# A change to a kernel

A Trainium2 kernel in Tile for eight cores. Each change is traced through the code before it is run; then its result is given, and at the end why.

## The inputs

From the reference program:

~~~python
kernel_name = 'mk_xattn_ffn_d1_seqx_r4_ef2cb3'
~~~

The reference program's inputs, by name, type and shape, before any split over the cores:

~~~text
x: bfloat16 [16, 256, 512]
fside_S2_0: bfloat16 [256]
ctx_2048: bfloat16 [16, 256, 512]
L0_xattn_k: bfloat16 [32, 512]
L0_ffn_gate_w: bfloat16 [64, 512]
L0_ffn_gate_up_proj: bfloat16 [64, 512, 384]
L0_ffn_down_proj: bfloat16 [64, 192, 512]
L0_ffn_shared_gate_w: bfloat16 [384, 512]
L0_ffn_shared_up_w: bfloat16 [384, 512]
L0_ffn_shared_down_w: bfloat16 [512, 384]
~~~

## The kernel

This version passes the check below.

~~~python
import concourse.bass as bass
from concourse import mybir
from concourse.masks import make_identity
F16 = mybir.dt.float16
BF = mybir.dt.bfloat16
F32 = mybir.dt.float32
I32 = mybir.dt.int32
U32 = mybir.dt.uint32
ALU = mybir.AluOpType
ACT = mybir.ActivationFunctionType
AX = mybir.AxisListType
MESH = ("core_a", "core_b", "hbm")
NB, NH, NI, L, P = 16, 4, 8, 512, 128
EPS = 1e-5
def input_shard_spec():
    return {
        "x": (None, MESH, None),
        "ctx_2048": (None, MESH, None),
        "fside_S2_0": (MESH,),
        "L0_xattn_k": (MESH, None),
        "L0_ffn_gate_up_proj": (MESH, None, None),
        "L0_ffn_down_proj": (MESH, None, None),
    }
def kernel(tc, ins, outs):
    nc = tc.nc
    out = outs[0]
    G8 = [list(range(8))]
    x_d, c_d, k_d, sk_d = ins["x"], ins["ctx_2048"], ins["L0_xattn_k"], ins["fside_S2_0"]
    gw_d = ins["L0_ffn_gate_w"]
    gu_d, dn_d = ins["L0_ffn_gate_up_proj"], ins["L0_ffn_down_proj"]
    sg_d, su_d, sd_d = ins["L0_ffn_shared_gate_w"], ins["L0_ffn_shared_up_w"], ins["L0_ffn_shared_down_w"]
    kp = nc.dram_tensor("kpad", [NH, 640], BF)
    agd = nc.dram_tensor("agd", [8, NH, P, L], F16)
    rsi = nc.dram_tensor("rsi", [4096 + 128, L], BF)
    from contextlib import ExitStack
    def rev(ap):
        return ap[:, ::-1]
    with ExitStack() as es:
        cst = es.enter_context(tc.sbuf_pool(name="cst", bufs=1))
        wk = es.enter_context(tc.sbuf_pool(name="wk", bufs=2))
        yp = es.enter_context(tc.sbuf_pool(name="yp", bufs=3))
        ps = es.enter_context(tc.psum_pool(name="ps", bufs=1))
        def pst(shape, dt, tag, bufs):
            return ps.tile(shape, dt, name=tag, tag=tag, bufs=bufs)
        zk = cst.tile([NH, 128], BF, name="zk")
        nc.gpsimd.memset(zk[:], 0.0)
        nc.gpsimd.dma_start(out=kp[:, 0:128], in_=zk[:])
        nc.scalar.dma_start(out=kp[:, 128:640], in_=k_d[:, :])
        x_sb = cst.tile([P, NH, L], BF, name="x_sb")
        c_sb = cst.tile([P, NH, L], BF, name="c_sb")
        T = cst.tile([P, NH, L], BF, name="T")
        kap = kp[:, :]
        skb = cst.tile([P, 32], BF, name="skb")
        gw = cst.tile([64, L], BF, name="gw")
        sgw = cst.tile([P, 3, L], BF, name="sgw")
        suw = cst.tile([P, 3, L], BF, name="suw")
        sdw = cst.tile([P, 4, 384], BF, name="sdw")
        wgu = cst.tile([P, 8, 4, 384], BF, name="wgu", tag="big")
        wdn = cst.tile([96, 8, 2, L], BF, name="wdn")
        for h in range(NH):
            nc.sync.dma_start(out=x_sb[:, h, :], in_=x_d[:, h * NI:(h + 1) * NI, :].rearrange("b i l -> i b l"))
            nc.sync.dma_start(out=c_sb[:, h, :], in_=c_d[:, h * NI:(h + 1) * NI, :].rearrange("b i l -> i b l"))
            if h == 0:
                nc.scalar.dma_start(out=T[:], in_=bass.AP(kap.tensor, 1, [[1, P], [640, NH], [1, L]]))
                nc.sync.dma_start(out=skb[:], in_=sk_d[:].unsqueeze(0).to_broadcast([P, 32]))
        nc.sync.dma_start(out=gw[:], in_=gw_d[:, :])
        nc.sync.dma_start(out=sgw[:], in_=sg_d[:, :].rearrange("(a p) f -> p a f", p=P))
        nc.sync.dma_start(out=suw[:], in_=su_d[:, :].rearrange("(a p) f -> p a f", p=P))
        nc.sync.dma_start(out=sdw[:], in_=sd_d[:, :].rearrange("(a p) f -> p a f", p=P))
        for e in range(8):
            nc.sync.dma_start(out=wgu[:, e], in_=gu_d[e].rearrange("(a p) f -> p a f", p=P))
            nc.sync.dma_start(out=wdn[:, e], in_=dn_d[e].rearrange("(a p) f -> p a f", p=96))
        zt = cst.tile([P, 4, L], BF, name="zt")
        nc.vector.memset(zt[:], 0.0)
        for q in range(8):
            nc.sync.dma_start(out=rsi[q * 512:(q + 1) * 512, :].rearrange("(p a) f -> p a f", a=4), in_=zt[:])
        idh = cst.tile([P, P], F16, name="idh")
        idb = cst.tile([P, P], BF, name="idb")
        make_identity(nc, idh[:])
        make_identity(nc, idb[:])
        E = cst.tile([P, NB], F16, name="E")
        with nc.allow_low_precision(reason="0/1 entries"):
            nc.vector.tensor_reduce(out=E[:], in_=idh[:].rearrange("p (i b) -> p b i", b=NB), axis=AX.X, op=ALU.add)
        Sel = cst.tile([P, 8 * 144], F16, name="Sel")
        nc.gpsimd.memset(Sel[:], 0.0)
        nc.vector.tensor_copy(Sel[:].rearrange("p (j x) -> p j x", x=144)[:, :, 0:NB], E[:].unsqueeze(1).to_broadcast([P, NI, NB]))
        Mi = cst.tile([P, NI], F32, name="Mi")
        nc.vector.tensor_reduce(out=Mi[:], in_=idh[:].rearrange("p (i b) -> p i b", b=NB), axis=AX.X, op=ALU.add)
        skm = cst.tile([P, NH, NI], F32, name="skm")
        nc.vector.tensor_tensor(out=skm[:], in0=skb[:].rearrange("p (h i) -> p h i", i=NI), in1=Mi[:].unsqueeze(1).to_broadcast([P, NH, NI]), op=ALU.mult)
        skp = cst.tile([P, NH], F32, name="skp")
        nc.vector.tensor_reduce(out=skp[:], in_=skm[:], axis=AX.X, op=ALU.add)
        Bo = cst.tile([P, NH, P], F16, name="Bo")
        for h in range(NH):
            nc.gpsimd.tensor_scalar(out=Bo[:, h, :].rearrange("p (j b) -> p j b", b=NB), in0=E[:].unsqueeze(1).to_broadcast([P, NI, NB]), scalar1=skp[:, h:h + 1], scalar2=None, op0=ALU.mult)
        U = cst.tile([P, P], BF, name="U")
        nc.gpsimd.memset(U[:], 1.0)
        nc.gpsimd.affine_select(out=U[:], in_=U[:], pattern=[[1, P]], compare_op=ALU.is_gt, fill=0.0, base=0, channel_multiplier=-1)
        io_s = cst.tile([P, P], F16, name="io_s")
        nc.gpsimd.iota(io_s[:], pattern=[[1, P]], base=0, channel_multiplier=0, allow_small_or_imprecise_dtypes=True)
        io_t = cst.tile([P, 32], F32, name="io_t")
        nc.gpsimd.iota(io_t[:], pattern=[[1, 32]], base=0, channel_multiplier=0, allow_small_or_imprecise_dtypes=True)
        io_p = cst.tile([P, 1], F32, name="io_p")
        nc.gpsimd.iota(io_p[:], pattern=[[1, 1]], base=0, channel_multiplier=1, allow_small_or_imprecise_dtypes=True)
        dump_p = cst.tile([P, 1], F32, name="dump_p")
        nc.gpsimd.iota(dump_p[:], pattern=[[1, 1]], base=4096, channel_multiplier=1, allow_small_or_imprecise_dtypes=True)
        pi = cst.tile([P, 1], I32, name="pi")
        nc.gpsimd.iota(pi[:], pattern=[[1, 1]], base=0, channel_multiplier=1)
        pr = cst.tile([P, 2], I32, name="pr")
        nc.vector.tensor_scalar(out=pr[:, 0:1], in0=pi[:], scalar1=7, scalar2=9, op0=ALU.bitwise_and, op1=ALU.logical_shift_left)
        nc.vector.tensor_scalar(out=pr[:, 1:2], in0=pi[:], scalar1=3, scalar2=None, op0=ALU.logical_shift_right)
        prf = cst.tile([P, 2], F32, name="prf")
        nc.vector.tensor_copy(prf[:], pr[:])
        rst = cst.tile([P, 8, 32], F16, name="rst")
        nc.vector.memset(rst[:], 1.0)
        nc.vector.memset(rst[:, :, 0:1], 0.0)
        RH = cst.tile([P, 8, 36], F16, name="RH")
        for e in range(8):
            nc.vector.tensor_copy(RH[:, e, 33:35], prf[:])
        nc.vector.memset(RH[:, :, 35:36], 1.0)
        mhalf = cst.tile([P, 1], F32, name="mhalf")
        nc.gpsimd.memset(mhalf[:], -0.5)
        gwT = cst.tile([P, 4, 64], BF, name="gwT")
        tp = pst([P, 4, 64], BF, "tp", 1)
        for f in range(4):
            nc.tensor.transpose(tp[:, f, :], gw[:, f * P:(f + 1) * P], idb[0:64, 0:64])
        nc.vector.tensor_copy(gwT[:], tp[:])
        WT_g = cst.tile([P, 4, 384], BF, name="WT_g")
        WT_u = cst.tile([P, 4, 384], BF, name="WT_u")
        WT_d = cst.tile([P, 3, L], BF, name="WT_d")
        def weight_T(k):
            src, dst, n, a = ((sgw, WT_g, 4, k), (suw, WT_u, 4, k - 3), (sdw, WT_d, 3, k - 6))[0 if k < 3 else 1 if k < 6 else 2]
            t = pst([P, n, P], BF, "tp", 1)
            for f in range(n):
                nc.tensor.transpose(t[:, f, :], src[:, a, f * P:(f + 1) * P], idb[:])
            nc.scalar.copy(dst[:, :, a * P:(a + 1) * P], t[:])
        xnT = cst.tile([P, 4, NH, P], F16, name="xnT")
        x2b = cst.tile([P, NH, L], BF, name="x2b")
        S = cst.tile([64, NB, NH, NI], BF, name="S")
        RT = cst.tile([P, 8, 32], BF, name="RT")
        rs_x = cst.tile([P, NH], F32, name="rs_x")
        mv_x = cst.tile([P, NH, 2], F32, name="mv_x")
        hid = cst.tile([P, 3, NH * P], F16, name="hid")
        vs, crs, ws, vcT, css, accs, xns, lgs, mxs, nms, exs, sms, rss, mvs, wts = ({} for _ in range(15))
        kvs, ys, yes, ycs = {}, {}, {}, {}
        def stats_x(h):
            st = wk.tile([P, 6], F32, name="stx")
            nc.vector.bn_stats(out=st[:], in_=x_sb[:, h, :])
            nc.vector.bn_aggr(out=mv_x[:, h, :], in_=st[:])
            nc.vector.tensor_scalar(out=rs_x[:, h:h + 1], in0=mv_x[:, h, 1:2], scalar1=EPS, scalar2=None, op0=ALU.add)
            nc.gpsimd.tensor_tensor(out=rs_x[:, h:h + 1], in0=rs_x[:, h:h + 1], in1=mhalf[:], op=ALU.pow)
        def prep(h):
            crs[h] = wk.tile([P, L], F16, name="cr")
            nc.gpsimd.tensor_copy(crs[h][:], c_sb[:, h, ::-1])
            vs[h] = wk.tile([P, L], F16, name="v")
            nc.vector.tensor_scalar(out=vs[h][:], in0=x_sb[:, h, ::-1], scalar1=mv_x[:, h, 0:1], scalar2=rs_x[:, h:h + 1], op0=ALU.subtract, op1=ALU.mult)
        def prep_w(h):
            ws[h] = wk.tile([P, L], F16, name="w_")
            nc.gpsimd.tensor_tensor(out=ws[h][:], in0=vs[h][:], in1=crs[h][:], op=ALU.mult)
        def prep_T(h):
            t = pst([P, 8, P], F16, "tp", 1)
            for m in range(4):
                nc.tensor.transpose(t[:, m, :], vs[h][:, (3 - m) * P:(4 - m) * P], idh[:])
            for m in range(4):
                nc.tensor.transpose(t[:, 4 + m, :], crs[h][:, (3 - m) * P:(4 - m) * P], idh[:])
            vcT[h] = wk.tile([P, 8, P], F16, name="vcT")
            nc.scalar.copy(vcT[h][:], t[:])
        def kv(s):
            h, g = divmod(s, 4)
            kvs[s] = yp.tile([P, 4, 2, P], F16, name="KV", bufs=4)
            for jj in range(2):
                j = g * 2 + jj
                va = vcT[h][:, 0:4, :].rearrange("p m (i b) -> p m i b", b=NB)
                ca = vcT[h][:, 4:8, j * 16:(j + 1) * 16].unsqueeze(2).to_broadcast([P, 4, NI, NB])
                nc.vector.tensor_tensor(out=kvs[s][:, :, jj, :].rearrange("p m (i b) -> p m i b", b=NB), in0=va, in1=ca, op=ALU.mult)
        def Y(s):
            h, g = divmod(s, 4)
            y = ys[s] = pst([P, 2, L], F32, "y", 2)
            for jj in range(2):
                for m in range(4):
                    nc.tensor.matmul(y[:, jj, m * P:], lhsT=kvs[s][:, m, jj, :], rhs=T[:, h, 0:L - m * P], start=(m == 0), stop=(m == 3), skip_group_check=True)
        def YE(s):
            yes[s] = yp.tile([P, 2, L], F16, name="ye")
            nc.scalar.copy(yes[s][:], ys[s][:])
        def YC(s):
            h, g = divmod(s, 4)
            ycs[s] = yp.tile([P, 2, L], F16, name="yc")
            nc.vector.tensor_tensor(out=ycs[s][:], in0=yes[s][:], in1=c_sb[:, h, :].unsqueeze(1).to_broadcast([P, 2, L]), op=ALU.mult)
        def SL(s):
            h, g = divmod(s, 4)
            if g == 0:
                accs[h] = pst([P, L], F32, "acc", 2)
                nc.tensor.matmul(accs[h][:], lhsT=idb[:], rhs=x_sb[:, h, :], start=True, stop=False)
            if g == 3:
                nc.tensor.matmul(accs[h][:], lhsT=idh[:], rhs=css[h][:], start=False, stop=False)
            for jj in range(2):
                j = g * 2 + jj
                nc.tensor.matmul(accs[h][:], lhsT=Sel[:, j * P:(j + 1) * P], rhs=ycs[s][:, jj, :], start=False, stop=(j == 7))
        def SP(h):
            sp_ = pst([P, L], F32, "sm", 1)
            nc.tensor.matmul(sp_[:], lhsT=Bo[:, h, :], rhs=ws[h][:], start=True, stop=True)
            lgs["sp"] = sp_
        def CS(h):
            css[h] = wk.tile([P, L], F16, name="cs")
            nc.vector.tensor_tensor(out=css[h][:], in0=lgs["sp"][:, ::-1], in1=c_sb[:, h, :], op=ALU.mult)
        def ln_a(h):
            st = wk.tile([P, 6], F32, name="bst")
            mvs[h] = wk.tile([P, 2], F32, name="bmv")
            rss[h] = wk.tile([P, 1], F32, name="brs")
            nc.vector.bn_stats(out=st[:], in_=accs[h][:])
            nc.vector.bn_aggr(out=mvs[h][:], in_=st[:])
            nc.vector.tensor_scalar(out=rss[h][:], in0=mvs[h][:, 1:2], scalar1=EPS, scalar2=None, op0=ALU.add)
            nc.gpsimd.tensor_tensor(out=rss[h][:], in0=rss[h][:], in1=mhalf[:], op=ALU.pow)
        n_ag = [0]
        def ln_b(h, cc):
            nb = wk.tile([P, 1], F32, name="nb")
            nc.vector.scalar_tensor_tensor(out=nb[:], in0=mvs[h][:, 0:1], scalar=-1.0, in1=rss[h][:], op0=ALU.mult, op1=ALU.mult)
            xns[h] = wk.tile([P, L], F16, name="xn")
            nc.scalar.activation(out=xns[h][:], in_=accs[h][:], func=ACT.Identity, bias=nb[:], scale=rss[h][:])
            n_ag[0] += cc.remote_dma_broadcast_einops(agd[:, h, :, :], xns[h][:], remote_sem=sem_ag, repeat="R p l -> S R p l")
            nc.scalar.copy(x2b[:, h, :], accs[h][:])
        def g_T(h):
            t3 = pst([P, 4, P], F16, "tp", 1)
            for m in range(4):
                nc.tensor.transpose(t3[:, m, :], xns[h][:, m * P:(m + 1) * P], idh[:])
            nc.scalar.copy(xnT[:, :, h, :], t3[:])
        def g_lg(h):
            lg = lgs[h] = pst([P, 64], F32, "sm", 1)
            for f in range(4):
                nc.tensor.matmul(lg[:], lhsT=xnT[:, f, h, :], rhs=gwT[:, f, :], start=(f == 0), stop=(f == 3))
            mxs[h] = wk.tile([P, 8], F32, name="mx")
            nc.vector.max(out=mxs[h][:], in_=lg[:])
            nms[h] = wk.tile([P, 1], F32, name="nm")
            nc.vector.tensor_scalar(out=nms[h][:], in0=mxs[h][:, 0:1], scalar1=-1.0, scalar2=None, op0=ALU.mult)
        def g_ex(h):
            exs[h] = wk.tile([P, 64], F32, name="ex")
            sms[h] = wk.tile([P, 1], F32, name="smx")
            nc.scalar.activation(out=exs[h][:], in_=lgs[h][:], func=ACT.Exp, bias=nms[h][:], scale=1.0, accum_out=sms[h][:])
        def g_wt(h):
            rc = wk.tile([P, 1], F32, name="rc")
            nc.vector.reciprocal(rc[:], sms[h][:])
            nc.vector.tensor_scalar(out=exs[h][:], in0=exs[h][:], scalar1=rc[:], scalar2=1e-30, op0=ALU.mult, op1=ALU.max)
            wts[h] = wk.tile([P, 64], BF, name="wt")
            nc.vector.scalar_tensor_tensor(out=wts[h][:], in0=lgs[h][:], scalar=mxs[h][:, 5:6], in1=exs[h][:], op0=ALU.is_ge, op1=ALU.mult)
        def g_S(h):
            t4 = pst([64, P], BF, "sm", 1)
            nc.tensor.transpose(t4[:], wts[h][:], idb[:])
            nc.vector.tensor_copy(S[:, :, h, :].rearrange("e b j -> e j b"), t4[:].rearrange("e (j b) -> e j b", b=NB))
        def sh_mm(dst, W, a, lo, hi):
            for f in range(4):
                nc.tensor.matmul(dst[:, lo:hi], lhsT=W[:, f, a * P:(a + 1) * P], rhs=xnT[:, f].rearrange("p h t -> p (h t)")[:, lo:hi], start=(f == 0), stop=(f == 3))
        with tc.collective(replica_groups=G8, shared_outs=[agd[:], RT[:]], sems=2) as cc:
            sem_ag, sem_rt = cc.sems
            with tc.manual_schedule(engines={mybir.EngineType.PE, mybir.EngineType.DVE, mybir.EngineType.Activation, mybir.EngineType.Pool}):
                stats_x(0)
                prep(0)
                prep_T(0)
                kv(0)
                stats_x(1)
                kv(1)
                prep_w(0)
                for s in range(16):
                    h, g = divmod(s, 4)
                    Y(s)
                    YE(s)
                    if s >= 2:
                        SL(s - 2)
                    if g == 0:
                        if h >= 1:
                            CS(h - 1)
                        if s >= 1:
                            YC(s - 1)
                        if h >= 2:
                            g_lg(h - 2)
                        if h + 1 < NH:
                            prep(h + 1)
                        if s + 2 < 16:
                            kv(s + 2)
                        if h >= 2:
                            g_ex(h - 2)
                        if h >= 1:
                            weight_T(2 * h - 2)
                    elif g == 1:
                        YC(s - 1)
                        if h >= 2:
                            g_wt(h - 2)
                        if h + 1 < NH:
                            prep_T(h + 1)
                            prep_w(h + 1)
                        if s + 2 < 16:
                            kv(s + 2)
                        if h < 2:
                            stats_x(h + 2)
                    elif g == 2:
                        if h >= 1:
                            ln_a(h - 1)
                        YC(s - 1)
                        if s + 2 < 16:
                            kv(s + 2)
                        if h >= 1:
                            ln_b(h - 1, cc)
                        if h >= 2:
                            g_S(h - 2)
                        if h >= 1:
                            weight_T(2 * h - 1)
                    else:
                        YC(s - 1)
                        if s + 2 < 16:
                            kv(s + 2)
                        if h >= 1:
                            g_T(h - 1)
                        SP(h)
                CS(3)
                YC(15)
                SL(14)
                SL(15)
                g_lg(2)
                g_ex(2)
                ln_a(3)
                g_wt(2)
                g_S(2)
                ln_b(3, cc)
                weight_T(6)
                weight_T(7)
                gu_p = pst([P, 2, L], F32, "y", 2)
                sh_mm(gu_p[:, 0, :], WT_g, 0, 0, 384)
                g_T(3)
                g_lg(3)
                sh_mm(gu_p[:, 1, :], WT_u, 0, 0, 384)
                g_ex(3)
                g_wt(3)
                g_S(3)
            n_rt = cc.remote_dma_broadcast_einops(RT[:], S[:].rearrange("e b h j -> e b (h j)"), remote_sem=sem_rt,
                                                  rearrange="R (S a) b t -> S (b R) a t")
            cc.wait_inc(sem_rt, n_rt, acquire=[RT[:]])
            cc.wait_inc(sem_ag, n_ag[0], acquire=[agd[:]])
        M = cst.tile([P, 8, 32], F16, name="M")
        nc.vector.tensor_scalar(out=M[:], in0=RT[:], scalar1=0.0, scalar2=None, op0=ALU.is_gt)
        C = cst.tile([P, 8, 32], F16, name="C")
        nc.vector.tensor_tensor_scan(out=C[:].rearrange("p e t -> p (e t)"), data0=rst[:].rearrange("p e t -> p (e t)"),
                                     data1=M[:].rearrange("p e t -> p (e t)"), initial=0.0, op0=ALU.mult, op1=ALU.add)
        tot = cst.tile([P, 8], BF, name="tot")
        nc.vector.tensor_copy(tot[:], C[:, :, 31])
        nc.vector.tensor_copy(RH[:, :, 0:32], C[:])
        bp = pst([P, 8], F32, "sm", 1)
        nc.tensor.matmul(bp[:], lhsT=U[:], rhs=tot[:], start=True, stop=True)
        bs = cst.tile([P, 8], F32, name="bs")
        nc.vector.tensor_copy(bs[:], bp[:])
        en = cst.tile([P, 8], F32, name="en")
        nc.vector.tensor_tensor(out=en[:], in0=bs[:], in1=tot[:], op=ALU.add)
        nc.vector.tensor_scalar(out=RH[:, :, 32], in0=bs[:], scalar1=128.0, scalar2=None, op0=ALU.min)
        oh = cst.tile([P, 8, P], F16, name="oh")
        oa = cst.tile([P, 8, P], F16, name="oa")
        Gp = pst([P, 8, 36], F32, "acc", 2)
        Wp = pst([P, 8, 32], F32, "acc", 2)
        for e in range(8):
            nc.vector.tensor_scalar(out=oa[:, e, :], in0=io_s[:], scalar1=bs[:, e:e + 1], scalar2=None, op0=ALU.is_ge)
            nc.vector.scalar_tensor_tensor(out=oh[:, e, :], in0=io_s[:], scalar=en[:, e:e + 1], in1=oa[:, e, :], op0=ALU.is_lt, op1=ALU.mult)
            nc.tensor.matmul(Gp[:, e, :], lhsT=oh[:, e, :], rhs=RH[:, e, :], start=True, stop=True)
            nc.tensor.matmul(Wp[:, e, :], lhsT=oh[:, e, :], rhs=RT[:, e, :], start=True, stop=True)
        Gs = cst.tile([P, 8, 4], F32, name="Gs")
        nc.vector.tensor_copy(Gs[:], Gp[:, :, 32:36])
        r0 = cst.tile([P, 8], F32, name="r0")
        nc.vector.tensor_scalar(out=r0[:], in0=Gs[:, :, 0], scalar1=-1.0, scalar2=io_p[:], op0=ALU.mult, op1=ALU.add)
        cm = cst.tile([P, 8, 32], F32, name="cm")
        nc.vector.tensor_tensor(out=cm[:], in0=Gp[:, :, 0:32], in1=r0[:].unsqueeze(2).to_broadcast([P, 8, 32]), op=ALU.is_le)
        u_ = cst.tile([P, 8], F32, name="u_")
        nc.vector.tensor_reduce(out=u_[:], in_=cm[:], axis=AX.X, op=ALU.add)
        row = cst.tile([P, 8], F32, name="row")
        nc.vector.scalar_tensor_tensor(out=row[:], in0=u_[:], scalar=16.0, in1=Gs[:, :, 1], op0=ALU.mult, op1=ALU.add)
        nc.vector.tensor_tensor(out=row[:], in0=row[:], in1=Gs[:, :, 2], op=ALU.add)
        gi = cst.tile([P, 8], I32, name="gi")
        nc.vector.tensor_copy(gi[:], row[:])
        sr = cst.tile([P, 8], F32, name="sr")
        nc.vector.scalar_tensor_tensor(out=sr[:], in0=row[:], scalar=dump_p[:], in1=Gs[:, :, 3], op0=ALU.subtract, op1=ALU.mult)
        si = cst.tile([P, 8], I32, name="si")
        nc.vector.tensor_scalar(out=si[:], in0=sr[:], scalar1=dump_p[:], scalar2=None, op0=ALU.add)
        eq = cst.tile([P, 8, 32], F32, name="eq")
        nc.vector.tensor_tensor(out=eq[:], in0=io_t[:].unsqueeze(1).to_broadcast([P, 8, 32]), in1=u_[:].unsqueeze(2).to_broadcast([P, 8, 32]), op=ALU.is_equal)
        nc.vector.tensor_tensor(out=eq[:], in0=Wp[:], in1=eq[:], op=ALU.mult)
        ww = cst.tile([P, 8], F32, name="ww")
        nc.vector.tensor_reduce(out=ww[:], in_=eq[:], axis=AX.X, op=ALU.add)
        giu, siu = gi[:].bitcast(U32), si[:].bitcast(U32)
        agf = agd[:].rearrange("r h p l -> (r h p) l")
        gx = cst.tile([P, 8, L], F16, name="gx")
        for e in range(8):
            nc.gpsimd.indirect_dma_start(out=gx[:, e, :], out_offset=None, in_=agf,
                                         in_offset=bass.IndirectOffsetOnAxis(ap=giu[:, e:e + 1], axis=0))
        weight_T(8)
        weight_T(9)
        for a in range(3):
            if a > 0:
                gu_p = pst([P, 2, L], F32, "y", 2)
                sh_mm(gu_p[:, 0, :], WT_g, a, 0, 512)
                sh_mm(gu_p[:, 1, :], WT_u, a, 0, 512)
            else:
                sh_mm(gu_p[:, 0, :], WT_g, a, 384, 512)
                sh_mm(gu_p[:, 1, :], WT_u, a, 384, 512)
            sg = wk.tile([P, 512], F16, name="sg")
            nc.scalar.activation(out=sg[:], in_=gu_p[:, 0, :], func=ACT.Silu)
            nc.vector.tensor_tensor(out=hid[:, a, :], in0=gu_p[:, 1, :], in1=sg[:], op=ALU.mult)
        base_o = cst.tile([P, NH, L], F32, name="base_o", tag="Td")
        for h in range(NH):
            o = pst([P, L], F32, "y", 2)
            for a in range(3):
                nc.tensor.matmul(o[:], lhsT=hid[:, a, h * P:(h + 1) * P], rhs=WT_d[:, a, :], start=(a == 0), stop=False)
            nc.tensor.matmul(o[:], lhsT=idb[:], rhs=x2b[:, h, :], start=False, stop=True)
            nc.scalar.copy(base_o[:, h, :], o[:])
        for e in range(8):
            t = pst([P, 4, P], F16, "tp", 1)
            for f in range(4):
                nc.tensor.transpose(t[:, f, :], gx[:, e, f * P:(f + 1) * P], idh[:])
            gxT = wk.tile([P, 4, P], F16, name="gxT")
            nc.vector.tensor_copy(gxT[:], t[:])
            gu = pst([96, 4, P], F32, "y", 2)
            for a in range(4):
                for f in range(4):
                    nc.tensor.matmul(gu[:, a, :], lhsT=wgu[:, e, f, a * 96:(a + 1) * 96], rhs=gxT[:, f, :], start=(f == 0), stop=(f == 3))
            sl = wk.tile([96, 2, P], F16, name="sl")
            nc.scalar.activation(out=sl[:], in_=gu[:, 0:2, :], func=ACT.Silu)
            hd = wk.tile([96, 2, P], F16, name="hd")
            nc.vector.tensor_tensor(out=hd[:], in0=gu[:, 2:4, :], in1=sl[:], op=ALU.mult)
            eo = pst([P, L], F32, "y", 2)
            for a in range(2):
                nc.tensor.matmul(eo[:], lhsT=hd[:, a, :], rhs=wdn[:, e, a, :], start=(a == 0), stop=(a == 1))
            eb = yp.tile([P, L], BF, name="eb")
            nc.scalar.activation(out=eb[:], in_=eo[:], func=ACT.Copy, scale=ww[:, e:e + 1])
            nc.gpsimd.indirect_dma_start(out=rsi[:, :], out_offset=bass.IndirectOffsetOnAxis(ap=siu[:, e:e + 1], axis=0),
                                         in_=eb[:], in_offset=None, compute_op=ALU.add)
        rout = cst.tile([P, NH, L], BF, name="rout")
        with tc.collective(replica_groups=G8, shared_outs=[rout[:]], shared_ins=[rsi[:]], sems=1) as cc:
            (s1,) = cc.sems
            n1 = cc.remote_dma_broadcast_einops(rout[:], rsi[0:4096, :], remote_sem=s1, reduce="R (S h p) n -> S p h n", op=ALU.add, sizes={"h": 4})
            cc.wait_inc(s1, n1, acquire=[rout[:]], acquire_for_writing=[rsi[:]])
        fin = cst.tile([P, NH, L], BF, name="fin")
        for h in range(NH):
            nc.vector.tensor_tensor(out=fin[:, h], in0=base_o[:, h], in1=rout[:, h], op=ALU.add)
        fall = cst.tile([P, 8, NH, L], BF, name="fall", tag="big")
        with tc.collective(replica_groups=G8, shared_outs=[fall[:]], sems=1) as cc:
            (s1,) = cc.sems
            n1 = cc.remote_dma_broadcast_einops(fall[:], fin[:], remote_sem=s1, repeat="R p h l -> S p R h l")
            cc.wait_inc(s1, n1, acquire=[fall[:]])
        ov = out[:, :, :].rearrange("b (rh j) l -> j b rh l", j=NI)
        for j in range(NI):
            eng = nc.sync if j % 2 else nc.scalar
            eng.dma_start(out=ov[j], in_=fall[j * 16:(j + 1) * 16].rearrange("p r h l -> p (r h) l"))
~~~

## The check

Each version is built for the chip and then run in the instruction-level simulator with its race detector on. The run must end, and the outputs must be finite and agree with the reference within bounds. A version can fail by a data race, a semaphore race, a deadlock, NaN or inf, wrong values, a read of memory that it has not written, or a refusal by the build. The simulator fills memory that was never written with NaN and refuses most reads of bytes that still belong to an earlier tile. Tile gives a tile its slot at its first write; tiles of one tag take their slots in the order in which the code first writes them, while other ready work may be reordered; a deadlock over slots is found when the kernel is built.

## Change 1, to the kernel above

~~~diff
--- before.py
+++ after.py
@@ -1,5 +1,6 @@
 import concourse.bass as bass
 from concourse import mybir
+from concourse.libnrt import PhysicalAddress, get_dma_mask_from_physical, logical_to_physical_core_id
 from concourse.masks import make_identity
 F16 = mybir.dt.float16
 BF = mybir.dt.bfloat16
@@ -55,7 +56,7 @@
         sgw = cst.tile([P, 3, L], BF, name="sgw")
         suw = cst.tile([P, 3, L], BF, name="suw")
         sdw = cst.tile([P, 4, 384], BF, name="sdw")
-        wgu = cst.tile([P, 8, 4, 384], BF, name="wgu", tag="big")
+        wgus = [cst.tile([P, 4, 4, 384], BF, name="wgu%d" % q, tag="big%d" % q) for q in range(2)]
         wdn = cst.tile([96, 8, 2, L], BF, name="wdn")
         for h in range(NH):
             nc.sync.dma_start(out=x_sb[:, h, :], in_=x_d[:, h * NI:(h + 1) * NI, :].rearrange("b i l -> i b l"))
@@ -68,7 +69,7 @@
         nc.sync.dma_start(out=suw[:], in_=su_d[:, :].rearrange("(a p) f -> p a f", p=P))
         nc.sync.dma_start(out=sdw[:], in_=sd_d[:, :].rearrange("(a p) f -> p a f", p=P))
         for e in range(8):
-            nc.sync.dma_start(out=wgu[:, e], in_=gu_d[e].rearrange("(a p) f -> p a f", p=P))
+            nc.sync.dma_start(out=wgus[e // 4][:, e % 4], in_=gu_d[e].rearrange("(a p) f -> p a f", p=P))
             nc.sync.dma_start(out=wdn[:, e], in_=dn_d[e].rearrange("(a p) f -> p a f", p=96))
         zt = cst.tile([P, 4, L], BF, name="zt")
         nc.vector.memset(zt[:], 0.0)
@@ -93,9 +94,12 @@
         Bo = cst.tile([P, NH, P], F16, name="Bo")
         for h in range(NH):
             nc.gpsimd.tensor_scalar(out=Bo[:, h, :].rearrange("p (j b) -> p j b", b=NB), in0=E[:].unsqueeze(1).to_broadcast([P, NI, NB]), scalar1=skp[:, h:h + 1], scalar2=None, op0=ALU.mult)
-        U = cst.tile([P, P], BF, name="U")
+        U = cst.tile([P, P], F16, name="U")
         nc.gpsimd.memset(U[:], 1.0)
         nc.gpsimd.affine_select(out=U[:], in_=U[:], pattern=[[1, P]], compare_op=ALU.is_gt, fill=0.0, base=0, channel_multiplier=-1)
+        Ui = cst.tile([P, P], F16, name="Ui")
+        nc.gpsimd.memset(Ui[:], 1.0)
+        nc.gpsimd.affine_select(out=Ui[:], in_=Ui[:], pattern=[[1, P]], compare_op=ALU.is_ge, fill=0.0, base=0, channel_multiplier=-1)
         io_s = cst.tile([P, P], F16, name="io_s")
         nc.gpsimd.iota(io_s[:], pattern=[[1, P]], base=0, channel_multiplier=0, allow_small_or_imprecise_dtypes=True)
         io_t = cst.tile([P, 32], F32, name="io_t")
@@ -114,7 +118,7 @@
         rst = cst.tile([P, 8, 32], F16, name="rst")
         nc.vector.memset(rst[:], 1.0)
         nc.vector.memset(rst[:, :, 0:1], 0.0)
-        RH = cst.tile([P, 8, 36], F16, name="RH")
+        RH = cst.tile([P, 8, 68], F16, name="RH")
         for e in range(8):
             nc.vector.tensor_copy(RH[:, e, 33:35], prf[:])
         nc.vector.memset(RH[:, :, 35:36], 1.0)
@@ -128,12 +132,17 @@
         WT_g = cst.tile([P, 4, 384], BF, name="WT_g")
         WT_u = cst.tile([P, 4, 384], BF, name="WT_u")
         WT_d = cst.tile([P, 3, L], BF, name="WT_d")
-        def weight_T(k):
-            src, dst, n, a = ((sgw, WT_g, 4, k), (suw, WT_u, 4, k - 3), (sdw, WT_d, 3, k - 6))[0 if k < 3 else 1 if k < 6 else 2]
-            t = pst([P, n, P], BF, "tp", 1)
-            for f in range(n):
-                nc.tensor.transpose(t[:, f, :], src[:, a, f * P:(f + 1) * P], idb[:])
-            nc.scalar.copy(dst[:, :, a * P:(a + 1) * P], t[:])
+        def weight_T(blocks):
+            t = pst([P, 8, P], BF, "y", 2)
+            q = 0
+            for src, dst, n, a in blocks:
+                for f in range(n):
+                    nc.tensor.transpose(t[:, q + f, :], src[:, a, f * P:(f + 1) * P], idb[:])
+                q += n
+            q = 0
+            for src, dst, n, a in blocks:
+                nc.scalar.copy(dst[:, :, a * P:(a + 1) * P], t[:, q:q + n, :])
+                q += n
         xnT = cst.tile([P, 4, NH, P], F16, name="xnT")
         x2b = cst.tile([P, NH, L], BF, name="x2b")
         S = cst.tile([64, NB, NH, NI], BF, name="S")
@@ -278,8 +287,6 @@
                             kv(s + 2)
                         if h >= 2:
                             g_ex(h - 2)
-                        if h >= 1:
-                            weight_T(2 * h - 2)
                     elif g == 1:
                         YC(s - 1)
                         if h >= 2:
@@ -301,8 +308,6 @@
                             ln_b(h - 1, cc)
                         if h >= 2:
                             g_S(h - 2)
-                        if h >= 1:
-                            weight_T(2 * h - 1)
                     else:
                         YC(s - 1)
                         if s + 2 < 16:
@@ -312,94 +317,103 @@
                         SP(h)
                 CS(3)
                 YC(15)
+                g_lg(2)
+                weight_T([(sgw, WT_g, 4, 0), (sgw, WT_g, 4, 1)])
                 SL(14)
+                g_ex(2)
                 SL(15)
-                g_lg(2)
-                g_ex(2)
                 ln_a(3)
                 g_wt(2)
+                weight_T([(suw, WT_u, 4, 0), (suw, WT_u, 4, 1)])
                 g_S(2)
                 ln_b(3, cc)
-                weight_T(6)
-                weight_T(7)
                 gu_p = pst([P, 2, L], F32, "y", 2)
                 sh_mm(gu_p[:, 0, :], WT_g, 0, 0, 384)
                 g_T(3)
+                sh_mm(gu_p[:, 1, :], WT_u, 0, 0, 256)
                 g_lg(3)
-                sh_mm(gu_p[:, 1, :], WT_u, 0, 0, 384)
                 g_ex(3)
                 g_wt(3)
+                weight_T([(sgw, WT_g, 4, 2), (suw, WT_u, 4, 2)])
                 g_S(3)
             n_rt = cc.remote_dma_broadcast_einops(RT[:], S[:].rearrange("e b h j -> e b (h j)"), remote_sem=sem_rt,
                                                   rearrange="R (S a) b t -> S (b R) a t")
             cc.wait_inc(sem_rt, n_rt, acquire=[RT[:]])
             cc.wait_inc(sem_ag, n_ag[0], acquire=[agd[:]])
         M = cst.tile([P, 8, 32], F16, name="M")
-        nc.vector.tensor_scalar(out=M[:], in0=RT[:], scalar1=0.0, scalar2=None, op0=ALU.is_gt)
         C = cst.tile([P, 8, 32], F16, name="C")
-        nc.vector.tensor_tensor_scan(out=C[:].rearrange("p e t -> p (e t)"), data0=rst[:].rearrange("p e t -> p (e t)"),
-                                     data1=M[:].rearrange("p e t -> p (e t)"), initial=0.0, op0=ALU.mult, op1=ALU.add)
-        tot = cst.tile([P, 8], BF, name="tot")
-        nc.vector.tensor_copy(tot[:], C[:, :, 31])
-        nc.vector.tensor_copy(RH[:, :, 0:32], C[:])
-        bp = pst([P, 8], F32, "sm", 1)
-        nc.tensor.matmul(bp[:], lhsT=U[:], rhs=tot[:], start=True, stop=True)
-        bs = cst.tile([P, 8], F32, name="bs")
-        nc.vector.tensor_copy(bs[:], bp[:])
-        en = cst.tile([P, 8], F32, name="en")
-        nc.vector.tensor_tensor(out=en[:], in0=bs[:], in1=tot[:], op=ALU.add)
-        nc.vector.tensor_scalar(out=RH[:, :, 32], in0=bs[:], scalar1=128.0, scalar2=None, op0=ALU.min)
-        oh = cst.tile([P, 8, P], F16, name="oh")
-        oa = cst.tile([P, 8, P], F16, name="oa")
-        Gp = pst([P, 8, 36], F32, "acc", 2)
-        Wp = pst([P, 8, 32], F32, "acc", 2)
-        for e in range(8):
-            nc.vector.tensor_scalar(out=oa[:, e, :], in0=io_s[:], scalar1=bs[:, e:e + 1], scalar2=None, op0=ALU.is_ge)
-            nc.vector.scalar_tensor_tensor(out=oh[:, e, :], in0=io_s[:], scalar=en[:, e:e + 1], in1=oa[:, e, :], op0=ALU.is_lt, op1=ALU.mult)
-            nc.tensor.matmul(Gp[:, e, :], lhsT=oh[:, e, :], rhs=RH[:, e, :], start=True, stop=True)
-            nc.tensor.matmul(Wp[:, e, :], lhsT=oh[:, e, :], rhs=RT[:, e, :], start=True, stop=True)
+        ge = cst.tile([P, 2, 8, P], F16, name="ge")
+        be = cst.tile([P, 2, 8], F16, name="be")
+        RHn = cst.tile([P, 8, 68], F16, name="RHn")
         Gs = cst.tile([P, 8, 4], F32, name="Gs")
-        nc.vector.tensor_copy(Gs[:], Gp[:, :, 32:36])
         r0 = cst.tile([P, 8], F32, name="r0")
-        nc.vector.tensor_scalar(out=r0[:], in0=Gs[:, :, 0], scalar1=-1.0, scalar2=io_p[:], op0=ALU.mult, op1=ALU.add)
         cm = cst.tile([P, 8, 32], F32, name="cm")
-        nc.vector.tensor_tensor(out=cm[:], in0=Gp[:, :, 0:32], in1=r0[:].unsqueeze(2).to_broadcast([P, 8, 32]), op=ALU.is_le)
+        eq = cst.tile([P, 8, 32], F32, name="eq")
         u_ = cst.tile([P, 8], F32, name="u_")
-        nc.vector.tensor_reduce(out=u_[:], in_=cm[:], axis=AX.X, op=ALU.add)
         row = cst.tile([P, 8], F32, name="row")
-        nc.vector.scalar_tensor_tensor(out=row[:], in0=u_[:], scalar=16.0, in1=Gs[:, :, 1], op0=ALU.mult, op1=ALU.add)
-        nc.vector.tensor_tensor(out=row[:], in0=row[:], in1=Gs[:, :, 2], op=ALU.add)
         gi = cst.tile([P, 8], I32, name="gi")
-        nc.vector.tensor_copy(gi[:], row[:])
         sr = cst.tile([P, 8], F32, name="sr")
-        nc.vector.scalar_tensor_tensor(out=sr[:], in0=row[:], scalar=dump_p[:], in1=Gs[:, :, 3], op0=ALU.subtract, op1=ALU.mult)
         si = cst.tile([P, 8], I32, name="si")
-        nc.vector.tensor_scalar(out=si[:], in0=sr[:], scalar1=dump_p[:], scalar2=None, op0=ALU.add)
-        eq = cst.tile([P, 8, 32], F32, name="eq")
-        nc.vector.tensor_tensor(out=eq[:], in0=io_t[:].unsqueeze(1).to_broadcast([P, 8, 32]), in1=u_[:].unsqueeze(2).to_broadcast([P, 8, 32]), op=ALU.is_equal)
-        nc.vector.tensor_tensor(out=eq[:], in0=Wp[:], in1=eq[:], op=ALU.mult)
         ww = cst.tile([P, 8], F32, name="ww")
-        nc.vector.tensor_reduce(out=ww[:], in_=eq[:], axis=AX.X, op=ALU.add)
+        gx = cst.tile([P, 8, L], F16, name="gx")
+        base_o = cst.tile([P, NH, L], F32, name="base_o", tag="Td")
         giu, siu = gi[:].bitcast(U32), si[:].bitcast(U32)
         agf = agd[:].rearrange("r h p l -> (r h p) l")
-        gx = cst.tile([P, 8, L], F16, name="gx")
-        for e in range(8):
-            nc.gpsimd.indirect_dma_start(out=gx[:, e, :], out_offset=None, in_=agf,
-                                         in_offset=bass.IndirectOffsetOnAxis(ap=giu[:, e:e + 1], axis=0))
-        weight_T(8)
-        weight_T(9)
-        for a in range(3):
-            if a > 0:
-                gu_p = pst([P, 2, L], F32, "y", 2)
-                sh_mm(gu_p[:, 0, :], WT_g, a, 0, 512)
-                sh_mm(gu_p[:, 1, :], WT_u, a, 0, 512)
-            else:
-                sh_mm(gu_p[:, 0, :], WT_g, a, 384, 512)
-                sh_mm(gu_p[:, 1, :], WT_u, a, 384, 512)
+        HV = (slice(0, 4), slice(4, 8))
+        def sh_act(a, gu_p):
             sg = wk.tile([P, 512], F16, name="sg")
             nc.scalar.activation(out=sg[:], in_=gu_p[:, 0, :], func=ACT.Silu)
             nc.vector.tensor_tensor(out=hid[:, a, :], in0=gu_p[:, 1, :], in1=sg[:], op=ALU.mult)
-        base_o = cst.tile([P, NH, L], F32, name="base_o", tag="Td")
+        with tc.manual_schedule(engines={mybir.EngineType.PE, mybir.EngineType.DVE, mybir.EngineType.Activation, mybir.EngineType.Pool}):
+            sh_mm(gu_p[:, 0, :], WT_g, 0, 384, 512)
+            sh_mm(gu_p[:, 1, :], WT_u, 0, 256, 512)
+            sh_act(0, gu_p)
+            nc.vector.tensor_scalar(out=M[:], in0=RT[:], scalar1=0.0, scalar2=None, op0=ALU.is_gt)
+            nc.vector.tensor_tensor_scan(out=C[:].rearrange("p e t -> p (e t)"), data0=rst[:].rearrange("p e t -> p (e t)"), data1=M[:].rearrange("p e t -> p (e t)"), initial=0.0, op0=ALU.mult, op1=ALU.add)
+            nc.scalar.copy(RH[:, :, 36:68], RT[:])
+            nc.scalar.copy(RH[:, :, 0:32], C[:])
+            gu1 = pst([P, 2, L], F32, "y", 2)
+            sh_mm(gu1[:, 0, :], WT_g, 1, 0, 512)
+            sh_mm(gu1[:, 1, :], WT_u, 1, 0, 512)
+            bp = pst([P, 2, 8], F32, "sm", 1)
+            nc.tensor.matmul(bp[:, 0, :], lhsT=U[:], rhs=C[:, :, 31], start=True, stop=True)
+            nc.tensor.matmul(bp[:, 1, :], lhsT=Ui[:], rhs=C[:, :, 31], start=True, stop=True)
+            nc.vector.tensor_scalar(out=be[:], in0=bp[:], scalar1=255.0, scalar2=None, op0=ALU.min)
+            nc.vector.tensor_copy(RH[:, :, 32], be[:, 0, :])
+            nc.scalar.mul(RHn[:], RH[:], -1.0)
+            sh_act(1, gu1)
+            Gp = []
+            for q in range(2):
+                for w in range(2):
+                    nc.vector.tensor_tensor(out=ge[:, w, HV[q], :], in0=io_s[:].unsqueeze(1).to_broadcast([P, 4, P]), in1=be[:, w, HV[q]].unsqueeze(2).to_broadcast([P, 4, P]), op=ALU.is_ge)
+                Gp.append(pst([P, 4, 68], F32, "acc", 2))
+                for e in range(4):
+                    nc.tensor.matmul(Gp[q][:, e, :], lhsT=ge[:, 0, q * 4 + e, :], rhs=RH[:, q * 4 + e, :], start=True, stop=False)
+                    nc.tensor.matmul(Gp[q][:, e, :], lhsT=ge[:, 1, q * 4 + e, :], rhs=RHn[:, q * 4 + e, :], start=False, stop=True)
+            def each(f):
+                for q in range(2):
+                    f(q, HV[q])
+            each(lambda q, v: nc.vector.tensor_scalar(out=r0[:, v], in0=Gp[q][:, :, 32], scalar1=-1.0, scalar2=io_p[:], op0=ALU.mult, op1=ALU.add))
+            each(lambda q, v: nc.vector.tensor_tensor(out=cm[:, v], in0=Gp[q][:, :, 0:32], in1=r0[:, v].unsqueeze(2).to_broadcast([P, 4, 32]), op=ALU.is_le))
+            each(lambda q, v: nc.vector.tensor_copy(Gs[:, v], Gp[q][:, :, 32:36]))
+            each(lambda q, v: nc.vector.tensor_reduce(out=u_[:, v], in_=cm[:, v], axis=AX.X, op=ALU.add))
+            each(lambda q, v: nc.vector.scalar_tensor_tensor(out=row[:, v], in0=u_[:, v], scalar=16.0, in1=Gs[:, v, 1], op0=ALU.mult, op1=ALU.add))
+            each(lambda q, v: nc.vector.tensor_tensor(out=gi[:, v], in0=row[:, v], in1=Gs[:, v, 2], op=ALU.add))
+            for e in range(8):
+                nc.gpsimd.indirect_dma_start(out=gx[:, e, :], out_offset=None, in_=agf,
+                                             in_offset=bass.IndirectOffsetOnAxis(ap=giu[:, e:e + 1], axis=0))
+            nc.vector.tensor_tensor(out=row[:], in0=row[:], in1=Gs[:, :, 2], op=ALU.add)
+            nc.vector.scalar_tensor_tensor(out=sr[:], in0=row[:], scalar=dump_p[:], in1=Gs[:, :, 3], op0=ALU.subtract, op1=ALU.mult)
+            nc.vector.tensor_scalar(out=si[:], in0=sr[:], scalar1=dump_p[:], scalar2=None, op0=ALU.add)
+            each(lambda q, v: nc.vector.tensor_tensor(out=eq[:, v], in0=io_t[:].unsqueeze(1).to_broadcast([P, 4, 32]), in1=u_[:, v].unsqueeze(2).to_broadcast([P, 4, 32]), op=ALU.is_equal))
+            each(lambda q, v: nc.vector.tensor_tensor(out=eq[:, v], in0=Gp[q][:, :, 36:68], in1=eq[:, v], op=ALU.mult))
+            each(lambda q, v: nc.vector.tensor_reduce(out=ww[:, v], in_=eq[:, v], axis=AX.X, op=ALU.add))
+            weight_T([(sdw, WT_d, 3, 0), (sdw, WT_d, 3, 1)])
+            weight_T([(sdw, WT_d, 3, 2), (sdw, WT_d, 3, 3)])
+            gu2 = pst([P, 2, L], F32, "y", 2)
+            sh_mm(gu2[:, 0, :], WT_g, 2, 0, 512)
+            sh_mm(gu2[:, 1, :], WT_u, 2, 0, 512)
+            sh_act(2, gu2)
         for h in range(NH):
             o = pst([P, L], F32, "y", 2)
             for a in range(3):
@@ -415,7 +429,7 @@
             gu = pst([96, 4, P], F32, "y", 2)
             for a in range(4):
                 for f in range(4):
-                    nc.tensor.matmul(gu[:, a, :], lhsT=wgu[:, e, f, a * 96:(a + 1) * 96], rhs=gxT[:, f, :], start=(f == 0), stop=(f == 3))
+                    nc.tensor.matmul(gu[:, a, :], lhsT=wgus[e // 4][:, e % 4, f, a * 96:(a + 1) * 96], rhs=gxT[:, f, :], start=(f == 0), stop=(f == 3))
             sl = wk.tile([96, 2, P], F16, name="sl")
             nc.scalar.activation(out=sl[:], in_=gu[:, 0:2, :], func=ACT.Silu)
             hd = wk.tile([96, 2, P], F16, name="hd")
@@ -435,12 +449,21 @@
         fin = cst.tile([P, NH, L], BF, name="fin")
         for h in range(NH):
             nc.vector.tensor_tensor(out=fin[:, h], in0=base_o[:, h], in1=rout[:, h], op=ALU.add)
-        fall = cst.tile([P, 8, NH, L], BF, name="fall", tag="big")
-        with tc.collective(replica_groups=G8, shared_outs=[fall[:]], sems=1) as cc:
-            (s1,) = cc.sems
-            n1 = cc.remote_dma_broadcast_einops(fall[:], fin[:], remote_sem=s1, repeat="R p h l -> S p R h l")
-            cc.wait_inc(s1, n1, acquire=[fall[:]])
-        ov = out[:, :, :].rearrange("b (rh j) l -> j b rh l", j=NI)
-        for j in range(NI):
-            eng = nc.sync if j % 2 else nc.scalar
-            eng.dma_start(out=ov[j], in_=fall[j * 16:(j + 1) * 16].rearrange("p r h l -> p (r h) l"))
+        falls = [cst.tile([P, 8, 2, L], BF, name="fall%d" % q, tag="big%d" % q) for q in range(2)]
+        with tc.collective(replica_groups=G8, shared_outs=[f[:] for f in falls], sems=2) as cc:
+            for arm in tc.SwitchCoreId([mybir.EngineType.Pool], n=512):
+                rank = arm.logical % 8
+                phys = [logical_to_physical_core_id(arm.logical - rank + r, arm.node_id_4, trn_type="TRN2") for r in range(8)]
+                pa = PhysicalAddress.from_phys(phys[0], node_id=arm.node_id_4)
+                for q in range(2):
+                    cc.remote_dma(falls[q][:, rank], fin[:, 2 * q:2 * q + 2], remote_sem=cc.sems[q], pid=pa.pnc, routing_id=pa.rid,
+                                  dma_engine_mask=get_dma_mask_from_physical(arm.pa.phys, phys[0]))
+                if rank == 0:
+                    total = sum(bin(get_dma_mask_from_physical(p, phys[0])).count("1") for p in phys)
+                    for q in range(2):
+                        cc.wait_inc(cc.sems[q], total, acquire=[falls[q][:]])
+        for q in range(2):
+            for j in range(NI):
+                eng = nc.sync if j % 2 else nc.scalar
+                ov = out[:, :, :].rearrange("b (r q h j) l -> q j b r h l", j=NI, h=2, q=2)
+                eng.dma_start(out=ov[q, j], in_=falls[q][j * 16:(j + 1) * 16])
~~~

### Trace

1. Hunks in order.
- Import of three libnrt names.
- `wgu` (tag "big") becomes `wgus[0..1]`, [P,4,4,384], tags "big0"/"big1"; the loads index `e // 4`, `e % 4`.
- `U` becomes F16; new `Ui` with `is_ge`.
- `RH` grows from 36 to 68 columns.
- `weight_T` takes a block list and uses PSUM tag "y" instead of "tp".
- The `weight_T` calls in the main loop go; calls appear in the tail.
- The tail is reordered; the second `sh_mm` stops at 256.
- The routing is rewritten in a second `manual_schedule`: `ge`, `be`, `RHn`, two `Gp` halves. `bs`, `en`, `oh`, `oa`, `tot` and `Wp` go.
- The expert matmul reads `wgus`.
- The final all-gather into `fall` becomes `cc.remote_dma` into `falls[q]`, with a wait under `rank == 0`; the stores read `falls`.

2. Space. `wgus` is 2 x 12288 bytes and each `falls` tile is 8*2*512*2 = 16384, so big0 + big1 = 32768, which equals the old "big" slot. Growth elsewhere is `RH` +512, `RHn` 1088, `Ui` 256, small `be`; `ge` (4096) replaces `oh` and `oa` (4096). About 2 KiB on a rough total near 185 KiB, against the roughly 208 KiB usable that the Trainium skill's "SBUF — State Buffer" page gives. Fits. PSUM: tp 1, y 2x2, acc 2, sm 1, eight banks. `t` [P,8,P] BF is 2048 bytes, one bank inside a two-bank slot.

3. Can tag "y" deadlock? Order: Y(14), Y(15), A (`sgw` 0,1), B (`suw` 0,1), `gu_p`, C (`sgw` 2, `suw` 2), `gu1`, D, E, `gu2`. A needs YE(14) and B needs YE(15), both earlier on Activation. `gu_p` needs A's two copies, queued before `g_ex(2)`. C needs B's copies, queued before `ln_b(3)`. `gu1` needs C's copies. D needs `sh_act(0)` to finish with `gu_p`, E needs `sh_act(1)`, `gu2` needs D's copies. Each release is queued ahead of its waiter, so no cycle.

4. Tag "sm": SP(3) is released by `CS(3)`, then `lg` of 2 by `g_wt(2)`, then `t4` of 2, `lg` of 3, `t4` of 3, `bp`. `g_lg(2)` now precedes SL(14), but `g_T(2)` ran at s=15 and `CS(3)` precedes on DVE. `g_ex(2)` sits before SL(15) and needs `lg` and its bias `nm`, both from `g_lg(2)`. Tag "acc": the `Gp` halves need accs[2] and accs[3], finished by `ln_b(2)` and `ln_b(3)`. No wait runs backwards.

5. Are weight blocks written before use? The early `sh_mm` calls read block 0 of WT_g (A) and of WT_u (B). `gu1` reads block 1 of each (A, B). `gu2` reads block 2 (C). WT_d blocks 0 to 3 come from D and E before the `base_o` loop. Token columns: gate 0:384 then 384:512; up 0:256 then 256:512. The second start clears bits, not data, and the columns are disjoint. Every column is covered once.

6. Is `ge[0]-ge[1]` the old one-hot? `U` selects earlier partitions, so `be[:,0]` is the begin; `Ui` includes the partition itself, so `be[:,1]` is the end. Let begin=3, end=5: at s=2 both are 0, at s=3 and 4 the difference is 1, at s=5 both are 1 and the products cancel through `RHn = -RH`. Integers reach 128*3584 = 458752, exact in fp32. At s beyond the total, all terms are A and -A, giving zeros; then `u_` is 32, the row 512 and `si` the dump row, as before. The clamp at 255 leaves every s below 128 unaffected, and 255 is exact in F16.

7. Groups in `Gp[q]`: for e=0 a start then an accumulate into the same 68 columns, closed before e=1 clears the bank's bits. Later groups use other columns, so nothing partial is lost; 4*68*4 = 1088 bytes fit a bank. `bp` has two complete groups. The DVE operations take one PSUM input each.

8. `RH` before `RHn`: columns 0:32 and 36:68 by Activation, 32 from `be`, 33:35 from `prf`, 35 by the memset. All are written. `gi` is formed from `row + Gs[...,2]` before `row` receives the same add, so it is counted once. The gather reads `agd` after its acquire. Routing closes.

9. The last collective. Every arm uses `pid=pa.pnc`, with `pa = PhysicalAddress.from_phys(phys[0], ...)`. Trip rank 0: writes its own `falls[0][:, 0]` and `falls[1][:, 0]`. Trip rank 3: writes core 0's `falls[q][:, 3]`. Trip rank 7: core 0's `falls[q][:, 7]`. Shapes agree, [P,2,L] on both sides. Who writes `falls` on core 3? The old `"R p h l -> S p R h l"` delivered to every S; in the new loop no destination other than `phys[0]` appears.

10. Semaphores on core 0: `total` sums the mask bits over the eight senders, once per q on a separate semaphore. Whether one increment per mask bit arrives is builder behaviour not printed. Cores 1 to 7 receive no increment and have no wait, so they do not hang there.

11. Does a peer overwrite `wgus` on core 0 early? A peer's `fin` needs `rout`, which needs core 0's `rsi`, complete only after its expert matmuls. That ordering holds.

12. Are the stores limited to core 0? `eng.dma_start(out=ov[q, j], in_=falls[q][j * 16:(j + 1) * 16])` stands outside the switch, with no condition. On cores 1 to 7, all sixteen stores therefore read `falls[q]`. The bytes there: slot big0 is 16384 bytes, of which `wgus[0]` wrote the first 12288 per partition and the final 4096 were never written. No instruction or remote write ever makes these bytes belong to `falls` on those cores. The simulator refuses exactly such a read.

13. The index split is right for core 0: head = r*4 + q*2 + h, and `"b (r q h j) l -> q j b r h l"` matches `fin[:, 2q:2q+2]`. Core 0's output would be correct. What remains open is whether the check tolerates the other cores' stale reads; the printed lines show no guard.

14. Weighing: the routing, slots and PSUM close. The one fault met on every schedule is the read of never-delivered `falls` on cores 1 to 7. The forecast is a refused read of stale or unwritten bytes; a pass is likely only if just core 0's result and reads count.

Verdict before the run: it reads memory that it has not written, or goes out of bounds (chance of passing: 40 in 100).

### Result

The version read memory that it had not written, or went out of bounds.

~~~text
concourse.bass_interp.WorkerFailure: Worker process crashed during simulation: 2 (exit code 1), 3 (exit code 1), 4 (exit code 1), 5 (exit code 1), 6 (exit code 1), 7 (exit code 1), 8 (exit code 1)
Worker 2 raised RuntimeError: Attempt to read data for sbuf tensor fall0_1323 (id: 220) accessed memory that's potentially conflicting with
- wgu0_118 (line 59, id: 15)
(The other workers' errors are in this exception's `raised`, and on stderr.)
~~~

## Trying a fix

Step 12, resting on step 9, found it. Workers 2 to 8 are likely cores 1 to 7; `fall0_1323` (id 220) is `falls[0]`, and `wgu0_118` (id 15, line 59) is `wgus[0]` in slot "big0". Every core stores, so every core needs both halves delivered.

~~~diff
--- before.py
+++ after.py
@@ -452,15 +452,7 @@
         falls = [cst.tile([P, 8, 2, L], BF, name="fall%d" % q, tag="big%d" % q) for q in range(2)]
         with tc.collective(replica_groups=G8, shared_outs=[f[:] for f in falls], sems=2) as cc:
-            for arm in tc.SwitchCoreId([mybir.EngineType.Pool], n=512):
-                rank = arm.logical % 8
-                phys = [logical_to_physical_core_id(arm.logical - rank + r, arm.node_id_4, trn_type="TRN2") for r in range(8)]
-                pa = PhysicalAddress.from_phys(phys[0], node_id=arm.node_id_4)
-                for q in range(2):
-                    cc.remote_dma(falls[q][:, rank], fin[:, 2 * q:2 * q + 2], remote_sem=cc.sems[q], pid=pa.pnc, routing_id=pa.rid,
-                                  dma_engine_mask=get_dma_mask_from_physical(arm.pa.phys, phys[0]))
-                if rank == 0:
-                    total = sum(bin(get_dma_mask_from_physical(p, phys[0])).count("1") for p in phys)
-                    for q in range(2):
-                        cc.wait_inc(cc.sems[q], total, acquire=[falls[q][:]])
+            for q in range(2):
+                n1 = cc.remote_dma_broadcast_einops(falls[q][:], fin[:, 2 * q:2 * q + 2], remote_sem=cc.sems[q], repeat="R p h l -> S p R h l")
+                cc.wait_inc(cc.sems[q], n1, acquire=[falls[q][:]])
         for q in range(2):
             for j in range(NI):
~~~

Each core now receives all eight slices of both halves, and its stores wait for 16 increments on that half's semaphore. `falls[q]` is [P, 8, 2, L] and each source [P, 2, L], so the repeat pattern fits, and space is unchanged. The split of the gather and of the stores into halves stays. The remaining risk is a value or race fault in the rewritten routing that the crash hid, or a refusal of the sliced source; both look small. Chance of passing: 87 in 100.

The patched version passed the check.

The run confirms that the refused read is gone and that the rewritten routing passes with it; no run tested a routing hunk alone, and the patched version was not run on a chip. The patch cures the fault: all eight cores now receive both halves. It gives up delivery to core 0 alone, and leaves the three imported libnrt names unused. Confining the stores to core 0 was the other place to mend.

## Why change 1 failed

The deciding rule, refusing a read of bytes that still belong to an earlier tile, comes from the stated check. Before the change the push with `repeat="R p h l -> S p R h l"` filled `fall` on every core, and that protected the same unconditional stores. On a chip the stores would copy expert weights, and behind them bytes that the kernel never wrote, into `out` on the seven cores; whether anyone reads it there is not printed (not run).

The trace in hindsight. The forecast was right. Steps 9 and 12 decided it.

Step 10 is false in "have no wait": a count announced in one arm holds a reader after the join, and the join pads the other arms up to it, so the stores on cores 1 to 7 wait for core 0's `total` too. Its conclusion of no hang stands.

The result settles step 13's open doubt: the other cores' stale reads are not tolerated. Step 10's doubt, one increment per mask bit, stays open, since the patched version drops `total` and the masks. Step 11's ordering is now needed on each core: a sender's `fin` needs `rout`, which is pulled from all eight cores' `rsi`, and so follows their expert matmuls. Step 6 is loose in "Integers reach 128*3584 = 458752": that is only a bound, since `prf` holds each of 0, 512, ..., 3584 sixteen times, which sums to 229376. Its conclusion, exact in fp32, stands. The patched version keeps the routing lines, and no second fault showed.

To carry over. When an all-to-all push becomes sends to fewer cores, list every later read of the destination tile and check that each core which runs the read has had those bytes written; a wait declared in one arm does not keep the other cores from reading.
